# A change to a kernel

A Trainium2 kernel in raw Bass. Each change is traced through the code before it is run; then its result is given, and at the end why.

## The inputs

The reference program's inputs, by name, type and shape:

~~~text
L0_attn_x: float32 [2, 2048, 256]
L0_attn_means: float32 [8, 256]
L0_attn_prompt_weight: float32 [16, 256]
L0_attn_x_proj_weight: float32 [64, 256]
L0_attn_dt_projs_weight: float32 [256, 32]
L0_attn_dt_projs_bias: float32 [256]
L0_attn_A_logs: float32 [256, 16]
L0_attn_Ds: float32 [256]
L0_ffn_w_gate: float32 [256, 8]
L0_ffn_w1: float32 [8, 256, 512]
L0_ffn_w3: float32 [8, 256, 512]
L0_ffn_w2: float32 [8, 512, 256]
~~~

## The kernel

This version passes the check below. Parts that the changes do not touch are left out, as marked.

~~~python
from contextlib import ExitStack
import concourse.bass as bass
from concourse import mybir
F32 = mybir.dt.float32
U32 = mybir.dt.uint32
I32 = mybir.dt.int32
ALU = mybir.AluOpType
ACT = mybir.ActivationFunctionType
AX = mybir.AxisListType.X
P = 128
BATCH, LEN, D = 2, 2048, 256
TOK = BATCH * LEN
NT = TOK // P
KC = D // P
NB = 8
NS, DTR = 16, 32
NX = DTR + 2 * NS
E, H = 8, 512
HC = H // P
ROWW = D + 1
FT = (2 * TOK) // P + E - 1
FTP = FT + 1
CH = 512
NCH = TOK // CH
CPB = LEN // CH
TPC = CH // P
DG = 32
G = D // DG
NH = 4
RING = 4
SPI = G
SCAN_STEPS = (3, 4, 6, 7)
# ... lines 33 to 42 stand in the diff
    with ExitStack() as ctx:
        def sb(name, shape, dt=F32):
            return ctx.enter_context(nc.sbuf_tensor(name, shape, dt))
        def sem(name):
            return ctx.enter_context(nc.semaphore(name))
        def dram(name, shape):
            return nc.dram_tensor(name, shape, F32, kind="Internal").ap()
        xs_d = dram("xs_d", [TOK, D + 1])
# ... lines 51 to 57 stand in the diff
        dd = late[:, 0:2048].rearrange("p (s r c) -> p s r c", s=2, r=2)
        w1 = sb("w1", [P, E * KC * H])
        w3 = sb("w3", [P, E * KC * H])
        oh_b = [w3[:, h * GRP * 2 * FTP:(h + 1) * GRP * 2 * FTP].rearrange("p (t a j) -> p t a j", t=GRP, a=2)
                for h in range(HOT)]
        oh_a = [w3[:, 3456 + h * GRP * P:3456 + (h + 1) * GRP * P].rearrange("p (t j) -> p t j", t=GRP) for h in range(HOT)]
        spare = w3[:, 6528:7040]
# ... lines 65 to 72 left out
        w2x = sb("w2x", [P, NT * ROWW])
        w2 = w2x[:, 0:E * HC * D]
# ... lines 75 to 78 left out
        idb = sb("idb", [P, TPC], U32)
        ids = sb("ids", [P, NT], U32)
        state = sb("state", [P, G * NH])
        keep = sb("keep", [P, NCH + 1])
# ... lines 83 to 97 stand in the diff
        flat = ring[:, :, :, :].rearrange("p a b c -> p (a b c)")
        def prep_buffers(v, el1, osort):
            return dict(xsr=v[:, 0:TPC * (D + 1)].rearrange("p (t c) -> p t c", c=D + 1),
                        xd=v[:, 2056:2056 + CH // 2], el=[v[:, 2568:3080], el1],
                        dd=[v[:, 3080 + 1024 * h:4104 + 1024 * h].rearrange("p (k c) -> p k c", k=2) for h in range(KC)],
                        osort=osort)
        osort = [sb("osort0", [NB, CH])[:, :], sb("osort1", [NB, CH])[:, :]]
        prep = [prep_buffers(pool, late[:, 3072:3584], osort[0]),
                prep_buffers(flat, flat[:, 5128:5640], osort[1])]
        ut = [v.rearrange("p (k c) -> p k c", k=KC) for v in (pool[:, 1032:2056], flat[:, 1032:2056], flat[:, 6144:7168])]
# ... lines 108 to 115 left out
        pos_a = sb("pos_a", [P, NT], U32)
        xin = ring[:, :, :, :].rearrange("p a b c -> p (a b c)").rearrange("p (t c) -> p t c", c=D)
        tmp = bc[:, :, :, :, :].rearrange("p a b c d -> p (a b c d)")
        room = [[tmp, 0, 2 * 2 * NH * CH], [late, 0, 4096]]
        def cut(n, parts=P):
            r = room[0] if room[0][1] + n <= room[0][2] else room[1]
            a = r[1]
            r[1] += n
            assert r[1] <= r[2]
            return r[0][0:parts, a:a + n]
# ... lines 126 to 132 stand in the diff
        lgT = cut(P)
        nat = cut(D * 3 + 64)
        stats = cut(2 * TPC * 6).rearrange("p (t c) -> p t c", c=6)
        mv = cut(2 * TPC * 2).rearrange("p (t c) -> p t c", c=2)
# ... lines 137 to 186 left out
        pd = fb[1]
        pt = ps("pt", 512)
        py = ps("py", 512)
        pz = py
        rows_ps = [(fa[0][:, :], fb[0][:, :]), (pb[:, 0:512], pb[:, 512:1024])]
# ... lines 192 to 210 stand in the diff
            eng.sem_inc(S["passed"], 1)
        def unit_index(chunk, g):
            return chunk * G + g
        def expert_turn(c, s):
            scans = len([m for m in SCAN_STEPS if m <= s])
            if isinstance(c, int) and c == 0:
                return s
            return c * (SPI + TPC) + (s + scans - TPC)
        REST_TURN = SPI * NCH + TPC * (NCH - 1)
# ... lines 220 to 226 left out
        def _(sp):
# ... lines 228 to 230 left out
            with sp.Fori(1, NCH // 2) as i:
                for h in range(2):
                    sp.wait_ge(x_sem[h], 16 * i)
                    apart(sp)
                    sp.dma_start(xin[:, bass.ds(8 * i + 4 * h, TPC), :],
# ... lines 236 to 242 stand in the diff
                sp.dma_start(acc_v[q], xin[:, TPC * q:TPC * q + TPC, :]).then_inc(S["acc_put"], 16)
            for e in range(E):
                load_up(e, w1, w1_in)
            sp.wait_ge(S["pad_ready"], 1)
            sp.dma_start(xn_d[TOK:TOK + P, :], pad).then_inc(S["xn_put"], 16)
            xn_v = xn_d[0:TOK, :].rearrange("(q j p) d -> q p j d", p=P, j=TPC)
            for q in range(NCH):
                sp.wait_ge(S[f"ln_rows{q % 2}"], TPC * (q // 2 + 1))
                sp.dma_start(xn_v[q], row[:, TPC * q:TPC * q + TPC, 0:D]).then_inc(S["xn_put"], 16)
            xs_v = xs_d.rearrange("(q j p) c -> q p j c", p=P, j=TPC)
            def load_sorted(c):
                sp.wait_ge(S[f"xs_put{c // CPB}"], 16 * NT // BATCH)
                if c >= 2:
# ... lines 256 to 264 stand in the diff
                    sp.dma_start(dd_d[D * c + P * h:D * c + P * h + P, :],
                                 prep[c % 2]["dd"][h].rearrange("p k c -> p (k c)")).then_inc(S[f"dd_put{c % 2}{h}"], 16)
            def store_bc(c):
                sp.wait_ge(S["pr_xd"], c + 1)
# ... lines 269 to 279 stand in the diff
                    apart(sp)
                    sp.wait_ge(S["du_put"], unit_index(c, g) - 1)
                apart(sp)
                for q in range(P // DG):
                    sp.dma_start(dd[DG * q:DG * q + DG, g % 2, :, :].rearrange("p k c -> p (k c)"),
                                 dd_d[bass.ds(unit_index(c, g) * DG, DG), :]).then_inc(dd_in[g % 2], 16)
            def load_bc(c, parity, quarters=range(P // DG)):
                for q in quarters:
                    for r in range(2):
                        n = r * NS + NH * q
                        src = bc_d[bass.ds(c, 1), n:n + NH, :].rearrange("o n c -> o (n c)").to_broadcast([DG, NH * CH])
                        sp.dma_start(bc[DG * q:DG * q + DG, parity, r, :, :] if isinstance(parity, int) else
                                     bc[DG * q:DG * q + DG, bass.ds(parity, 1), r, :, :], src).then_inc(S["bc_in"], 16)
            def load_down(e):
                sp.dma_start(w2[:, e * HC * D:(e + 1) * HC * D].rearrange("p (k d) -> p k d", k=HC),
                             w2_in[e].rearrange("(k p) d -> p k d", p=P)).then_inc(S["w2_in"], 16)
            load_sorted(0)
            sp.wait_ge(S["acc_put"], 16 * NCH)
            sp.wait_ge(S["ln_rows0"], NT // 2)
            sp.wait_ge(S["ln_rows1"], NT // 2)
            load_sorted(1)
# ... lines 301 to 327 stand in the diff
                    load_bc(0, 0, [c - 2])
                if c == 3:
                    for h in range(KC):
                        sp.wait_ge(S[f"dd_put0{h}"], 16)
                    load_dd(0, 0)
                    load_dd(0, 1)
            for n in range(KC * 2):
# ... lines 335 to 344 stand in the diff
                        load_dd(c, s)
                    if s == 3:
                        if not isinstance(c, int):
                            sp.wait_ge(S["hc_done"], G * c)
                            apart(sp)
                        sp.wait_ge(S["bc_in"], 128 * (c + 1))
# ... lines 351 to 375 stand in the diff
            po.memset(ident[:, :], 0.0).then_inc(S["pool_step"], 1)
            po.memset(fold[:, :], 0.0).then_inc(S["pool_step"], 1)
            po.memset(tri, 1.0).then_inc(S["pool_step"], 1)
            po.wait_ge(S["pool_step"], 3)
            po.affine_select(out=ident[:, :], in_=ident[:, :], compare_op=ALU.not_equal, fill=1.0, base=0,
                             pattern=[[-1, P]], channel_multiplier=1).then_inc(S["pool_const"], 1)
            for q in range(P // DG):
                po.affine_select(out=fold[:, :], in_=fold[:, :], compare_op=ALU.not_equal, fill=1.0, base=-DG * q,
                                 pattern=[[-1, DG]], channel_multiplier=1).then_inc(S["pool_step"], 1)
# ... lines 385 to 387 left out
            po.iota(row_u.bitcast(I32)[:, :, D:D + 1], [[P, NT], [0, 1]], base=0, channel_multiplier=1).then_inc(S["pool_const"], 1)
# ... lines 389 to 393 left out
            po.iota(c512, [[CH, NCH]], base=0, channel_multiplier=0, allow_small_or_imprecise_dtypes=True).then_inc(S["pool_const"], 1)
            po.iota(iota512[:, :], [[1, CH]], base=0, channel_multiplier=0, allow_small_or_imprecise_dtypes=True).then_inc(S["pool_const"], 1)
            def scatter(dst, index, t, done):
                po.indirect_dma_start(dst[:, :], bass.IndirectOffsetOnAxis(ap=index[:, t:t + 1], axis=0),
                                      row[:, t, 0:dst.shape[1]], None).then_inc(done, 16)
            for i in range(NCH // 2):
                po.wait_ge(S["ln_stats"], i + 1)
                for t in range(2 * TPC * i + TPC, 2 * TPC * (i + 1)):
                    po.tensor_scalar(row[:, t, 0:D], xin[:, t, :], mean[:, t:t + 1], rstd[:, t:t + 1], ALU.subtract,
                                     ALU.mult).then_inc(S["ln_rows1"], 1)
            po.wait_ge(S["ln_rows1"], NT // 2)
            po.wait_ge(S["pad_ready"], 1)
            po.dma_start(out[TOK:TOK + P, :], pad).then_inc(S["added"], 16)
            po.wait_ge(S["pos_ready"], 1)
            po.wait_ge(S["ln_rows0"], NT // 2)
# ... lines 409 to 411 left out
            def gather(j, slot):
                fixed = isinstance(j, int)
                po.wait_ge(meta_in[slot % 2], 16 * (j // 2 + 1) if fixed else 8 * j + (16 if slot % 2 == 0 else 8))
                if not fixed:
                    apart(po)
                if not fixed or j >= 4:
                    po.wait_ge(S["xtr_done"], j - 3)
                if not fixed:
                    apart(po)
                po.indirect_dma_start(xr[slot % 4], None, xn_d[:, :],
                                      bass.IndirectOffsetOnAxis(ap=meta.bitcast(U32)[:, slot, 0:1], axis=0)).then_inc(xr_in[slot % 4], 16)
            po.wait_ge(S["xn_put"], 16 * (NCH + 1))
            po.wait_ge(S["pr_tr"], NCH - 1)
            po.wait_ge(S["pr_ids"], NCH - 1)
            gather(0, 0)
            gather(1, 1)
            for h in range(KC):
                po.wait_ge(S[f"dd_put0{h}"], 16 * NCH // 2)
            gather(2, 2)
            gather(3, 3)
            def add_expert(turn, j, slot, parity):
# ... lines 433 to 437 left out
                po.indirect_dma_start(out[:, :], bass.IndirectOffsetOnAxis(ap=meta.bitcast(U32)[:, slot, 0:1], axis=0),
                                      ye[:, parity, :], None, compute_op=ALU.add).then_inc(S["added"], 16)
# ... lines 440 to 448 left out
            def turn(c):
                for s in range(SPI):
# ... lines 451 to 453 left out
                    po.wait_ge(S["h_ready"], unit_index(c, s) + 1)
                    if not isinstance(c, int):
                        apart(po)
                    for half in range(2):
# ... lines 458 to 461 left out
                        ins = po.tensor_tensor(r, r, c_rows, ALU.mult)
                    ins.then_inc(S["hc_done"], 1)
# ... lines 464 to 467 left out
            for i, (kind, n) in enumerate(REST_ADDS):
                if kind == "expert":
                    if n + 4 < FT:
                        gather(n + 4, (n + 4) % SPI)
                    add_expert(REST_TURN + i, n, n % SPI, n % 2)
# ... lines 473 to 476 left out
        def _(ac):
            for group, name in ((((mnat, means_in), (pnat, prompt_in), (xpnat, xproj_in),
                                  (dtnat, dtw_in.rearrange("(k p) r -> p k r", p=P)),
# ... lines 480 to 486 stand in the diff
                for dst, src in group:
                    ac.dma_start(dst, src).then_inc(S[name], 16)
            ac.wait_ge(S["const_in"], 16 * CONST_LOADS)
# ... lines 490 to 492 left out
            ac.copy(xprojT[:, :, :].rearrange("p k c -> p (k c)"), pt[:, 0:128]).then_inc(S["small_cp"], 1)
            ac.copy(wg[:, :, 0:NB], pt[:, 128:144].rearrange("p (k r) -> p k r", k=KC)).then_inc(S["small_cp"], 1)
            ac.copy(mT, pt[:, 144:160].rearrange("p (k r) -> p k r", k=KC)).then_inc(S["small_cp"], 1)
            ac.copy(pT, pt[:, 160:192].rearrange("p (k r) -> p k r", k=KC)).then_inc(S["small_cp"], 1)
            for at in (0, NX):
                ac.copy(dtwT[at:at + DTR, :], pt[at:at + DTR, 192:448]).then_inc(S["small_cp"], 1)
            ac.wait_ge(S["ln_mm"], 2)
            ac.wait_ge(S["dve_const"], 1)
            ac.copy(cpT[:, DTR + NS:NX], py[0:NB, 0:NS]).then_inc(S["cp_ready"], 1)
            def deviation(i):
                ac.wait_ge(S["ln_var"], i + 1)
                ac.activation(sd, rt, ACT.Sqrt).then_inc(S["ln_sd"], 1)
            deviation(0)
            for q in range(NCH):
# ... lines 507 to 509 left out
                for k, src in enumerate((fa[q % 2], fb[q % 2])):
                    ac.copy(xnT[:, q % 2, k, :], src[:, :]).then_inc(S["ln_ev"], 1)
# ... lines 512 to 514 left out
                ac.copy(lgT, pt[:, 0:P]).then_inc(S["ln_lgt"], 1)
            ac.wait_ge(S["sqrt_v"], 1)
            ac.activation(rn, var, ACT.Sqrt, scale=float(D)).then_inc(S["sqrt_done"], 1)
# ... lines 518 to 520 left out
            ac.wait_ge(S["const2_in"], 16 * CONST2_LOADS)
            ac.activation(aneg[:, :], aneg[:, :], ACT.Exp).then_inc(S["aneg_exp"], 1)
            def take_u(c):
                ac.wait_ge(S["pr_tr"], c + 1)
# ... lines 525 to 531 stand in the diff
                xd = prep[c % 2]["xd"]
                ac.wait_ge(S["pr_x"], c + 1)
                if c >= 2:
# ... lines 535 to 537 left out
                ac.copy(xd, x_ps[c % 2]).then_inc(S["pr_xd"], 1)
# ... lines 539 to 554 left out
            def exps(c, g):
                u = unit_index(c, g)
                ac.wait_ge(dd_in[g % 2], 64 * (c * (G // 2) + g // 2 + 1))
                if isinstance(c, int) and c == 0 and g == 0:
                    for h in range(KC):
                        ac.wait_ge(S[f"dd_put1{h}"], 16 * NCH // 2)
                    ac.wait_ge(S["pr_re"], KC * NCH)
                if not (isinstance(c, int) and c == 0 and g < RING):
                    ac.wait_ge(S["sum_done"], u - RING + 1)
                for n in range(NH):
                    ins = ac.activation(ring[:, g % RING, n, :], dd[:, g % 2, 0, :], ACT.Exp,
                                        scale=aneg[:, NH * g + n:NH * g + n + 1])
                ins.then_inc(S["exp_done"], 1)
            def put_du(c, g):
                if not (isinstance(c, int) and c == 0 and g == 0):
                    ac.wait_ge(S["dbu_done"], 2 * unit_index(c, g))
                ac.copy(pd[:, :], dd[:, g % 2, 1, :]).then_inc(S["du_put"], 1)
            def take_y(c, g, last=False):
                u = unit_index(c, g)
                ac.wait_ge(S["ytr_done"], u + 1)
                if not last:
                    ac.wait_ge(S["sum_done"], u + 2)
                if g == 0 and not (isinstance(c, int) and c == 0):
                    ac.wait_ge(S["yb_done"], c)
                ac.copy(ya[:, :, DG * g:DG * g + DG], pz[:, 384:512].rearrange("p (j d) -> p j d", j=TPC)).then_inc(S["ya_done"], 1)
            def hand_over(c):
                ac.wait_ge(S["ya_done"], G * (c + 1))
                ac.wait_ge(S["added"], landed(expert_turn(c, SCAN_STEPS[-1]) - 1))
                ac.copy(idb[:, :], ids[:, bass.ds(c * TPC, TPC)]).then_inc(S["idb_done"], 1)
                ac.wait_ge(S["idb_done"], c + 1)
                ac.copy(yb[:, :, :].rearrange("p t c -> p (t c)"), ya[:, :, :].rearrange("p t c -> p (t c)")).then_inc(S["yb_done"], 1)
            def take_sum(c, g):
                u = unit_index(c, g)
                ac.wait_ge(S["sum_done"], u + 1)
                if not (isinstance(c, int) and c == 0 and g == 0):
                    ac.wait_ge(S["ytr_done"], u)
                ac.copy(y1[:, :], pz[:, 256:384]).then_inc(S["y1_done"], 1)
            def weigh(g):
                ac.wait_ge(S["oh_b_done"], g + 1)
                for t in range(GRP):
                    at = GRP * g + t
# ... lines 596 to 607 stand in the diff
                softplus_abs(c)
                softplus_exp(c)
                if c + 1 < NCH:
# ... lines 611 to 619 stand in the diff
            def evac_ht(j):
                ac.wait_ge(S["htr_done"], j + 1)
                ac.copy(ht, pt[:, :]).then_inc(S["ht_done"], 1)
            def evac_y(j, parity, slot, turn):
                ac.wait_ge(S["w2_done"], j + 1)
                if turn is not None:
                    ac.wait_ge(S["added"], landed(turn))
                ac.activation(ye[:, parity, :], py[:, 0:D], ACT.Copy, scale=meta[:, slot, 1:2]).then_inc(S["ye_done"], 1)
# ... lines 628 to 631 left out
            def take_units(c, k):
# ... lines 633 to 639 left out
                elif not (isinstance(c, int) and c == 0):
                    take_sum(c - 1, k + G - 2)
            def turn(c):
                exps(c, 0)
                for s in range(SPI):
                    j = SPI * c + 1 + s
                    tanh(j, (s + 1) % 2)
                    put_du(c, s)
# ... lines 648 to 654 stand in the diff
                        hand_over(c - 1)
                    evac_y(j - 1, s % 2, s, expert_turn(c, s - 2) if s >= 2 else
# ... lines 657 to 662 stand in the diff
            def turn_of(j):
                return REST_TURN + REST_ADDS.index(("expert", j)) if j >= SPI * NCH else expert_turn(NCH - 1, j - SPI * (NCH - 1))
            for j in REST:
                tanh(j, j % 2)
                evac_ht(j - 1)
                if j - REST[0] < 3:
# ... lines 669 to 675 stand in the diff
            evac_ht(FT - 1)
            evac_y(FT - 1, (FT - 1) % 2, (FT - 1) % SPI, turn_of(FT - 3))
        @block.vector
        def _(ve):
            chained = [0]
            def link(ins, base=0):
                chained[0] += 1
                ins.then_inc(S["chain"], 1)
                ve.wait_ge(S["chain"], base + chained[0])
            ve.memset(wg[:, :, 2 * NB:DG], 0.0)
            ve.memset(pad, 0.0).then_inc(S["pad_ready"], 1)
# ... lines 687 to 691 left out
            ve.wait_ge(S["const_in"], 16 * CONST_LOADS)
            ve.tensor_tensor_reduce(mjunk, mnat, mnat, 1.0, 0.0, ALU.mult, ALU.add, msum).then_inc(S["norm_sq"], 1)
# ... lines 694 to 696 left out
            ve.tensor_scalar(mnrm, mnat, mrec, None, ALU.mult).then_inc(S["norm_ready"], 1)
            before_ln = chained[0]
            LN_LINKS = 7
            with ve.Fori(0, NCH // 2) as i:
                base = i * LN_LINKS
                q8 = 2 * TPC * i
                for h in range(2):
                    ve.wait_ge(x_sem[h], 16 * (i + 1))
                    for t in range(TPC * h, TPC * h + TPC):
                        ins = ve.bn_stats(stats[:, t, :], xin[:, bass.ds(q8 + t, 1), :].rearrange("p o d -> p (o d)"))
                link(ins, base)
                apart(ve)
                for t in range(2 * TPC):
                    ins = ve.bn_aggr(mv[:, t, :], stats[:, t, :])
# ... lines 711 to 713 left out
                ve.tensor_scalar(rt, mv[:, :, 1], EPS_LN, None, ALU.add).then_inc(S["ln_var"], 1)
                ve.wait_ge(S["ln_var"], i + 1)
                ve.wait_ge(S["ln_sd"], i + 1)
# ... lines 717 to 720 left out
                link(ve.tensor_tensor(rs, rs, sd, ALU.mult), base)
                ve.tensor_copy(rstd[:, bass.ds(q8, 2 * TPC)], rs).then_inc(S["ln_stats"], 1)
                for t in range(TPC):
                    ve.tensor_scalar(row[:, bass.ds(q8 + t, 1), 0:D].rearrange("p o d -> p (o d)"),
                                     xin[:, bass.ds(q8 + t, 1), :].rearrange("p o d -> p (o d)"),
                                     mv[:, t, 0:1], rs[:, t:t + 1], ALU.subtract, ALU.mult).then_inc(S["ln_rows0"], 1)
            assert chained[0] - before_ln == LN_LINKS
            chained[0] = before_ln + LN_LINKS * (NCH // 2)
            ve.wait_ge(S["ln_rows0"], NT // 2)
# ... lines 730 to 738 stand in the diff
            def over_t(v):
                return v.rearrange("p (o k) -> p o k", o=1).to_broadcast([P, NT, NB])
            def first_largest(src, top, onehot):
                link(ve.tensor_reduce(top, src, AX, ALU.max))
                link(ve.tensor_tensor(eq, src, over_k(top), ALU.is_equal))
                link(ve.tensor_tensor(eq, eq, over_t(km8), ALU.mult))
# ... lines 745 to 783 left out
            ve.tensor_tensor(prf[:, 1, :], pr, mx, ALU.mult).then_inc(S["probs_ready"], 1)
# ... lines 785 to 823 left out
            ve.tensor_scalar(aneg[:, :], aneg[:, :], -1.0, None, ALU.mult).then_inc(S["aneg_exp"], 1)
            def one_hots(g):
                at = GRP * g % NT
# ... lines 827 to 833 left out
                ve.tensor_tensor(oh_b[g % HOT][:, :, 0, :], oh_b[g % HOT][:, :, 1, :],
                                 idp1[:, at:at + GRP].rearrange("p (t o) -> p t o", o=1).to_broadcast(shape),
                                 ALU.mult).then_inc(S["oh_b_done"], 1)
# ... lines 837 to 844 left out
                ve.tensor_copy(tab[:, :, 1], inv[:, 1, :]).then_inc(S["tab_ready"], 1)
# ... lines 846 to 906 left out
            def silu(j, parity):
# ... lines 908 to 912 left out
                ve.scalar_tensor_tensor(s, s, 0.5, fb[0][:, :], ALU.mult, ALU.mult).then_inc(S["silu_done"], 1)
            silu(0, 0)
            def turn(c):
                ve.wait_ge(S["bc_in"], 128 * (c + 1))
# ... lines 917 to 925 left out
        def _(pe):
            pe.wait_ge(S["const_in"], 16 * CONST_LOADS)
            pe.wait_ge(S["pool_const"], 1)
            pe.wait_ge(S["norm_ready"], 1)
            for k in range(KC):
# ... lines 931 to 935 left out
                for at in (0, NX):
                    ins = pe.matmul(pt[at:at + DTR, 192 + P * k:192 + P * k + P], dtnat[:, k, :], ident[:, :], start=True,
                                    stop=True, tile_position=(0, at))
            ins.then_inc(S["small_tr"], 1)
            pe.wait_ge(S["small_cp"], 6)
            for k in range(KC):
                ins = pe.matmul(py[0:NB, 0:NS], mT[:, k, :], pT[:, k, :], start=(k == 0), stop=(k == KC - 1))
            ins.then_inc(S["ln_mm"], 2)
            pe.wait_ge(S["cp_ready"], 1)
            def turn_tokens(q):
# ... lines 946 to 948 left out
                for t in range(TPC):
                    pe.wait_ge(S[f"ln_rows{h}"], TPC * (q // 2) + t + 1)
                    for k, dst in enumerate((fa[h], fb[h])):
                        ins = pe.transpose(dst[:, P * t:P * t + P], row[:, TPC * q + t, P * k:P * k + P], ident[:, :])
                ins.then_inc(S["ln_tr"], 1)
# ... lines 954 to 957 left out
            for q in range(NCH):
# ... lines 959 to 963 left out
                for k in range(KC):
                    for t in range(TPC):
                        ins = pe.matmul(pt[DG * t:DG * t + DG, 0:P], wg[:, k, :], xnT[:, q % 2, k, P * t:P * t + P],
                                        start=(k == 0), stop=(k == KC - 1), tile_position=(0, DG * t))
                ins.then_inc(S["ln_mm"], 1)
# ... lines 969 to 976 left out
            def turn_rows(c):
# ... lines 978 to 982 left out
                else:
                    pe.wait_ge(S["pr_ut"], KC * (c - 1))
                for t in range(TPC):
                    for k in range(KC):
                        ins = pe.transpose(rows_ps[c % 2][k][:, P * t:P * t + P], prep[c % 2]["xsr"][:, t, P * k:P * k + P],
                                           ident[:, :])
                ins.then_inc(S["pr_tr"], 1)
            def project(c):
                buf = prep[c % 2]
                pe.wait_ge(S["pr_ut"], KC * (c + 1))
# ... lines 993 to 996 left out
                for k in range(KC + 1):
                    lhs, rhs = (xprojT[:, k, :], ut[c % 3][:, k, :]) if k < KC else (cpT[:, :], buf["osort"])
                    for to, tokens in halves:
                        ins = pe.matmul(x_ps[c % 2][to, :], lhs, rhs[:, tokens], start=(k == 0), stop=(k == KC),
                                        tile_position=(0, to.start))
                ins.then_inc(S["pr_x"], 1)
            def project_delta(c):
                pe.wait_ge(S["pr_xd"], c + 1)
                for turn, done in ((0, "pr_dh"), (1, "pr_dp")):
                    for h in range(KC):
                        n = (h + turn) % 2
                        at = NX * n
                        if turn == 0 and c:
                            pe.wait_ge(S["pr_re"], KC * (c - 1) + h + 1)
                        if turn == 1:
                            pe.wait_ge(S[f"pr_dh{h}"], c + 1)
                        pe.matmul(delta_ps[h][:, CH // 2 * n:CH // 2 * n + CH // 2], dtwT[at:at + DTR, P * h:P * h + P],
                                  prep[c % 2]["xd"][at:at + DTR, :], start=True, stop=True,
# ... lines 1015 to 1031 stand in the diff
                pe.wait_ge(S["y1_done"], u + 1)
                if not (isinstance(c, int) and c == 0 and g == 0):
                    pe.wait_ge(S["ya_done"], u)
                pe.transpose(pz[:, 384:512], y1[:, :], ident[:, :]).then_inc(S["ytr_done"], 1)
            def invert(g):
                pe.wait_ge(S["oh_a_done"], g + 1)
                pe.wait_ge(S["oh_p_done"], g + 1)
                for t in range(GRP):
                    ins = pe.matmul(py[:, 0:2 * FTP], oh_a[g % HOT][:, t, :], oh_b[g % HOT][:, t, :, :].rearrange("p a j -> p (a j)"),
                                    start=(g == 0 and t == 0), stop=(g == NGRP - 1 and t == GRP - 1))
                ins.then_inc(S["inv_step"], 1)
# ... lines 1043 to 1046 left out
            for c in range(NCH):
                project(c)
                if c == 0:
                    invert(NGRP - 1)
# ... lines 1051 to 1053 left out
            def turn_x(slot, landed, bank=pt):
                pe.wait_ge(xr_in[slot], landed)
                for k in range(KC):
                    ins = pe.transpose(bank[:, P * k:P * k + P], xr[slot][:, P * k:P * k + P], ident[:, :])
                ins.then_inc(S["xtr_done"], 1)
# ... lines 1059 to 1071 stand in the diff
                pe.wait_ge(S["silu_done"], j + 1)
# ... lines 1073 to 1091 stand in the diff
                    turn_y(c, k - 3)
                elif not (isinstance(c, int) and c == 0):
                    turn_y(c - 1, k + G - 3)
                if k >= 2:
                    if not (isinstance(c, int) and c == NCH):
                        fold_states(c, k - 2)
                elif not (isinstance(c, int) and c == 0):
                    fold_states(c - 1, k + G - 2)
            def units_read(c, k):
                first = isinstance(c, int) and c == 0
                if not (first and k < 3):
                    pe.wait_ge(S["ya_done"], G * c + k - 2)
                if not (first and k < 2):
                    pe.wait_ge(S["y1_done"], min(G * NCH, G * c + k - 1) if isinstance(c, int) else G * c + k - 1)
            def turn(c):
# ... lines 1107 to 1113 stand in the diff
                    fold_units(c, s)
# ... lines 1115 to 1130 stand in the diff
                if j - REST[0] < 3:
                    fold_units(NCH, j - REST[0])
                if j + 1 < FT:
                    after_scan = j - REST[0] >= 3
                    if after_scan:
                        pe.wait_ge(S["ya_done"], G * NCH)
                    else:
                        pe.wait_ge(S["ht_done"], j)
# ... lines 1139 to 1150 stand in the diff
def kernel(**inputs):
    import numpy as _np
    import concourse.bacc as _bacc
    from concourse import mybir as _mybir
# ... lines 1155 to 1168 left out
~~~

## The check

Each version is built for the chip and then run in the instruction-level simulator with its race detector on. The run must end, and the outputs must be finite and agree with the reference within bounds. A version can fail by a data race, a semaphore race, a deadlock, NaN or inf, wrong values, a read of memory that it has not written, or a refusal by the build. The simulator fills memory that was never written with NaN and refuses most reads of bytes that still belong to an earlier tile.

## Change 1, to the kernel above

~~~diff
--- before.py
+++ after.py
@@ -33,10 +33,11 @@
 REST_SCAN_STEPS = (1, 2, 3, 4)
 assert len(SCAN_STEPS) == TPC and SCAN_STEPS[-1] == SPI - 1
 REST = range(SPI * NCH + 1, FT)
-CONST_LOADS, CONST2_LOADS = 5, 6 + G
+CONST_LOADS, CONST2_LOADS = 5, 8
 GRP = 8
 NGRP = 2 * NT // GRP
 HOT = 3
+EARLY = 2
 EPS_LN, EPS_NORM = 1e-5, 1e-12
 BIG = 3.0e38
 def program(nc, x_in, means_in, prompt_in, xproj_in, dtw_in, dtb_in, alog_in, ds_in, gate_in, w1_in, w3_in, w2_in, out):
@@ -51,7 +52,6 @@
         xn_d = dram("xn_d", [TOK + P, D])
         bc_d = dram("bc_d", [NCH, 2 * NS, CH])
         dd_d = dram("dd_d", [NCH * D, 2 * CH])
-        u_d = dram("u_d", [NCH * D, CH])
         ring = sb("ring", [P, RING, NH, CH])
         bc = sb("bc", [P, 2, 2, NH, CH])
         late = sb("late", [P, 2 * 2 * CH + 2 * TPC * D])
@@ -83,15 +83,15 @@
         aneg = sb("aneg", [P, G * NH])
         ident = sb("ident", [P, P])
         fold = sb("fold", [P, DG])
-        skip = sb("skip", [DG, D])
+        skip = sb("skip", [P, D])
+        dcol = sb("dcol", [P, KC])
         y1 = sb("y1", [P, P])
         meta = sb("meta", [P, SPI, 2])
         tab = sb("tab", [P, FTP, 2])
         etab = sb("etab", [1, FTP], I32)
         pool = sb("pool", [P, 5128])
         xr = [pool[:, at:at + D] for at in (0, 256, 3072, 3328)]
-        ug = pool[0:DG, 3584:4608].rearrange("p (s c) -> p s c", s=2)
-        xt = pool[:, 512:1024].rearrange("p (s c) -> p s c", s=2)
+        xt = [pool[:, at:at + D] for at in (512, 768, 3584, 3840)]
         sg = pool[:, 1024:2048].rearrange("p (s c) -> p s c", s=2)
         ht = pool[:, 2048:2560]
         ye = pool[:, 2560:3072].rearrange("p (s c) -> p s c", s=2)
@@ -126,7 +126,6 @@
         xnT = cut(2 * KC * CH).rearrange("p (s k c) -> p s k c", s=2, k=KC)
         lg = cut(NT * 16).rearrange("p (t c) -> p t c", c=16)
         pad = cut(D)
-        dcol = cut(G, DG)
         ones = cut(2 * NB * NT)
         tri = cut(P)
         wg = cut(KC * DG).rearrange("p (k c) -> p k c", k=KC)
@@ -192,19 +191,18 @@
         x_ps = [fa[1][:, 0:CH // 2], fa[1][:, CH // 2:CH]]
         inv = py[:, 0:2 * FTP].rearrange("p (a j) -> p a j", a=2)
         delta_ps = [fb[1], pt]
-        names = """passed x_in0 x_in1 const_in const2_in pad_ready xn_put w13_in w2_in ln_stats ln_var ln_sd ln_rows0 ln_rows1
+        names = """passed x_in0 x_in1 const_in const2_in pad_ready xn_put w1_in w3_in w2_in ln_stats ln_var ln_sd ln_rows0 ln_rows1
         ln_tr ln_ev ln_mm ln_lgt ln_back skip_ready acc_put pool_const dve_const small_tr small_cp cp_ready norm_sq
         norm_sqrt norm_ready sqrt_v sqrt_done chain masks_ready ranks_ready gap_ready exp_gap probs_ready pos_ready
         ffn_pos_ready pool_step xs_put0 xs_put1 oh_a_done oh_e_done oh_b_done oh_p_done inv_step tab_ready aneg_exp xs_in0 xs_in1 pr_tr pr_ut pr_os pr_x
         pr_xd pr_dp0 pr_dp1 pr_dh0 pr_dh1 pr_ab pr_ex pr_ln pr_de pr_du bc_put0 bc_put1 dd_put00 dd_put01 dd_put10
-        dd_put11 u_put0 u_put1 u_put2 ug_in0 ug_in1 pr_ids pr_re bc_in dd_in0 dd_in1 exp_done du_put dbu_done scan_done h_ready hc_done sum_done y1_done
+        dd_put11 pr_ids pr_re bc_in dd_in0 dd_in1 exp_done du_put dbu_done scan_done h_ready hc_done sum_done y1_done
         ytr_done ya_done yb_done idb_done meta_in0 meta_in1 xr_in0 xr_in1 xr_in2 xr_in3 xtr_done xt_done a_done b_done tanh_done s1_done silu_done
         htr_done ht_done w2_done ye_done added""".split()
         S = {n: sem(n) for n in names}
         x_sem = [S["x_in0"], S["x_in1"]]
         dd_in = [S["dd_in0"], S["dd_in1"]]
         xr_in = [S[f"xr_in{k}"] for k in range(4)]
-        ug_in = [S["ug_in0"], S["ug_in1"]]
         meta_in = [S["meta_in0"], S["meta_in1"]]
         block = ctx.enter_context(nc.Block())
         def apart(eng):
@@ -236,7 +234,7 @@
                                  x_v[bass.ds(2 * i + h, 1), :, :, :].rearrange("o p j d -> (o p) j d")).then_inc(x_sem[h], 16)
             def load_up(e, w, src):
                 sp.dma_start(w[:, e * KC * H:(e + 1) * KC * H].rearrange("p (k h) -> p k h", k=KC),
-                             src[e].rearrange("(k p) h -> p k h", p=P)).then_inc(S["w13_in"], 16)
+                             src[e].rearrange("(k p) h -> p k h", p=P)).then_inc(S["w1_in" if w is w1 else "w3_in"], 16)
             acc_v = out[0:TOK, :].rearrange("(q j p) d -> q p j d", p=P, j=TPC)
             for q in range(NCH):
                 sp.wait_ge(x_sem[q % 2], 16 * (q // 2 + 1))
@@ -256,9 +254,6 @@
                     sp.wait_ge(S["pr_tr"], c - 1)
                     sp.wait_ge(S["pr_ids"], c - 1)
                 sp.dma_start(prep[c % 2]["xsr"], xs_v[c]).then_inc(S[f"xs_in{c % 2}"], 16)
-            def store_u(c):
-                sp.wait_ge(S["pr_ut"], KC * (c + 1))
-                sp.dma_start(u_d[D * c:D * c + D, :].rearrange("(k p) t -> p k t", p=P), ut[c % 3]).then_inc(S[f"u_put{c % 3}"], 16)
             def store_dd(c):
                 for h in range(KC):
                     sp.wait_ge(S["pr_du"], KC * c + h + 1)
@@ -269,11 +264,6 @@
                 for n in range(2):
                     sp.dma_start(bc_d[c][:, CH // 2 * n:CH // 2 * n + CH // 2],
                                  prep[c % 2]["xd"][NX * n + DTR:NX * n + NX, :]).then_inc(S[f"bc_put{c % 2}"], 16)
-            def load_u(c, g):
-                if not (isinstance(c, int) and c == 0 and g < 2):
-                    sp.wait_ge(S["sum_done"], unit_index(c, g) - 1)
-                    apart(sp)
-                sp.dma_start(ug[:, g % 2, :], u_d[bass.ds(unit_index(c, g) * DG, DG), :]).then_inc(ug_in[g % 2], 16)
             def load_dd(c, g):
                 if not (isinstance(c, int) and c == 0 and g < 2):
                     sp.wait_ge(S["exp_done"], unit_index(c, g) - 1)
@@ -301,27 +291,26 @@
             def load_meta(j, slot, parity):
                 sp.dma_start(meta[:, slot, :], tab[:, bass.ds(j, 1), :].rearrange("p o c -> p (o c)")).then_inc(meta_in[parity], 16)
             load_sorted(2)
-            store_u(0)
             store_bc(0)
             for c in range(NCH):
                 if c + 3 < NCH:
                     load_sorted(c + 3)
                 if c + 1 < NCH:
-                    store_u(c + 1)
                     store_bc(c + 1)
                 store_dd(c)
-                if c == 0:
+                if c == NCH // 2 - 1:
+                    sp.wait_ge(S["tab_ready"], 1)
+                    for j in range(4):
+                        if j >= 2:
+                            sp.wait_ge(meta_in[j % 2], 16)
+                        load_meta(j, j, j % 2)
                     for h in range(2):
                         sp.wait_ge(S[f"xs_put{h}"], 16 * NT // BATCH)
                     sp.wait_ge(S["xn_put"], 16 * (NCH + 1))
                     sp.wait_ge(S["inv_step"], NGRP)
-                    sp.wait_ge(S["tab_ready"], 1)
-                    for j in range(5):
-                        if j >= 2:
-                            sp.wait_ge(meta_in[j % 2], 16 * (j // 2))
-                        load_meta(j, j, j % 2)
-                load_down(c)
-                load_up(c, w3, w3_in)
+                if NCH // 2 <= c < NCH // 2 + EARLY:
+                    load_up(c - NCH // 2, w3, w3_in)
+                    load_down(c - NCH // 2)
                 if c == 2:
                     sp.wait_ge(S["bc_put0"], 32)
                 if 2 <= c < 2 + P // DG:
@@ -335,10 +324,6 @@
                 sp.wait_ge(S[f"dd_put{n // 2}{n % 2}"], 16 * NCH // 2)
             for n in range(2):
                 sp.wait_ge(S[f"bc_put{n}"], 32 * NCH // 2)
-            for n in range(3):
-                sp.wait_ge(S[f"u_put{n}"], 16 * ((NCH - 1 - n) // 3 + 1))
-            load_u(0, 0)
-            load_u(0, 1)
             def turn(c):
                 for s in range(SPI):
                     if not (isinstance(c, int) and s < 2):
@@ -351,25 +336,26 @@
                         if not isinstance(c, int):
                             apart(sp)
                     j = SPI * c + 1 + s
-                    sp.wait_ge(S["xtr_done"], j + 2)
+                    sp.wait_ge(S["xtr_done"], j + 1)
                     if not isinstance(c, int):
                         apart(sp)
-                    sp.wait_ge(meta_in[(s + 1) % 2], 16 * (SPI // 2 * c + (s + 3) // 2 + 1))
+                    sp.wait_ge(meta_in[s % 2], 16 * (SPI // 2 * c + (s + 2) // 2 + 1))
                     if not isinstance(c, int):
                         apart(sp)
-                    load_meta(j + 4, (s + 5) % SPI, (s + 1) % 2)
-                    if not (isinstance(c, int) and s < 2):
-                        load_u(c, s)
+                    load_meta(j + 3, (s + 4) % SPI, s % 2)
                     if 3 <= s < 3 + P // DG:
                         load_bc((c + 1) % NCH, (c + 1) % 2, [s - 3])
+                    if isinstance(c, int) and s + EARLY < E:
+                        load_up(s + EARLY, w3, w3_in)
+                        load_down(s + EARLY)
             turn(0)
             with sp.Fori(1, NCH) as c:
                 turn(c)
             for j in REST:
-                if j + 4 < FT:
-                    sp.wait_ge(S["xtr_done"], j + 2)
-                    sp.wait_ge(meta_in[j % 2], 16 * ((j + 2) // 2 + 1))
-                    load_meta(j + 4, (j + 4) % SPI, j % 2)
+                if j + 3 < FT:
+                    sp.wait_ge(S["xtr_done"], j + 1)
+                    sp.wait_ge(meta_in[(j + 3) % 2], 16 * ((j + 1) // 2 + 1))
+                    load_meta(j + 3, (j + 3) % SPI, (j + 3) % 2)
             sp.wait_ge(S["bc_in"], 128 * (NCH + 1))
         @block.gpsimd
         def _(po):
@@ -480,7 +466,7 @@
                                   (wg[:, :, NB:2 * NB], gate_in.rearrange("(k p) e -> p k e", p=P))), "const_in"),
                                 ((*((dtb[:, k:k + 1], dtb_in[P * k:P * k + P].rearrange("(p o) -> p o", o=1))
                                     for k in range(KC)),
-                                  *((dcol[:, g:g + 1], ds_in[DG * g:DG * g + DG].rearrange("(p o) -> p o", o=1)) for g in range(G)),
+                                  *((dcol[:, k:k + 1], ds_in[P * k:P * k + P].rearrange("(p o) -> p o", o=1)) for k in range(KC)),
                                   *((aneg[DG * q:DG * q + DG, :].rearrange("p (g n) -> p g n", g=G),
                                      alog_in.rearrange("(g d) (q n) -> q d g n", d=DG, n=NH)[q])
                                     for q in range(P // DG))), "const2_in")):
@@ -525,7 +511,6 @@
                 if c >= 3:
                     ac.wait_ge(S["pr_x"], c - 2)
                     ac.wait_ge(S["pr_du"], KC * (c - 2))
-                    ac.wait_ge(S[f"u_put{c % 3}"], 16 * (c // 3))
                 for k in range(KC):
                     ac.copy(ut[c % 3][:, k, :], rows_ps[c % 2][k]).then_inc(S["pr_ut"], 1)
             def take_x(c):
@@ -596,12 +581,11 @@
                     ins = ac.activation(oh_b[g % HOT][:, t, 1, :], oh_b[g % HOT][:, t, 1, :], ACT.Copy,
                                         scale=prf[:, at // NT, at % NT:at % NT + 1])
                 ins.then_inc(S["oh_p_done"], 1)
-            for g in range(NGRP - 2):
+            for g in range(NGRP - 1):
                 weigh(g)
             take_u(0)
-            weigh(NGRP - 2)
+            weigh(NGRP - 1)
             take_x(0)
-            weigh(NGRP - 1)
             for c in range(NCH):
                 if c + 1 < NCH:
                     take_u(c + 1)
@@ -611,9 +595,9 @@
                     take_x(c + 1)
                 softplus_ln(c)
             ac.wait_ge(S["aneg_exp"], 2)
-            def evac_xt(j, parity, bank=pt):
+            def evac_xt(j, slot, bank=pt):
                 ac.wait_ge(S["xtr_done"], j + 1)
-                ac.copy(xt[:, parity, :], bank[:, 0:D]).then_inc(S["xt_done"], 1)
+                ac.copy(xt[slot], bank[:, 0:D]).then_inc(S["xt_done"], 1)
             def tanh(j, parity):
                 ac.wait_ge(S["a_done"], j + 1)
                 ac.activation(sg[:, parity, :], fa[parity][:, :], ACT.Tanh, scale=0.5).then_inc(S["tanh_done"], 1)
@@ -648,7 +632,7 @@
                     evac_ht(j - 1)
                     take_units(c, s)
                     ac.wait_ge(S["b_done"], j)
-                    evac_xt(j + 1, s % 2)
+                    evac_xt(j + 1, (s + 2) % 4)
                     if s + 1 < SPI:
                         exps(c, s + 1)
                     if s == 2 and not isinstance(c, int):
@@ -657,6 +641,8 @@
                            None if isinstance(c, int) else expert_turn(c - 1, SPI - 1) - (1 - s))
             for n in range(2):
                 ac.wait_ge(S[f"bc_put{n}"], 32 * NCH // 2)
+            for h in range(KC):
+                ac.wait_ge(S[f"dd_put0{h}"], 16 * NCH // 2)
             turn(0)
             with ac.Fori(1, NCH) as c:
                 turn(c)
@@ -669,7 +655,7 @@
                     take_units(NCH, j - REST[0])
                 if j + 1 < FT:
                     ac.wait_ge(S["b_done"], j)
-                    evac_xt(j + 1, (j + 1) % 2, pd if j - REST[0] >= 3 else pt)
+                    evac_xt(j + 1, (j + 1) % 4, pd if j - REST[0] >= 3 else pt)
                 if j - REST[0] == 2:
                     hand_over(NCH - 1)
                 evac_y(j - 1, (j - 1) % 2, (j - 1) % SPI, turn_of(j - 3))
@@ -730,9 +716,8 @@
             ve.engine_nop().then_inc(S["sqrt_v"], 1)
             ve.wait_ge(S["const2_in"], 16 * CONST2_LOADS)
             ve.wait_ge(S["pool_const"], 1)
-            ve.tensor_tensor(skip[:, :].rearrange("p (g d) -> p g d", g=G),
-                             ident[0:DG, 0:DG].rearrange("p (o d) -> p o d", o=1).to_broadcast([DG, G, DG]),
-                             dcol.rearrange("p (g o) -> p g o", o=1).to_broadcast([DG, G, DG]), ALU.mult).then_inc(S["skip_ready"], 1)
+            for k in range(KC):
+                ve.tensor_scalar(skip[:, P * k:P * k + P], ident[:, :], dcol[:, k:k + 1], None, ALU.mult).then_inc(S["skip_ready"], 1)
             ve.wait_ge(S["ln_rows1"], NT // 2)
             def over_k(v):
                 return v.rearrange("p (t o) -> p t o", o=1).to_broadcast([P, NT, NB])
@@ -1015,17 +1000,13 @@
                                   tile_position=(at, 0)).then_inc(S[f"{done}{h}"], 1)
             def fold_states(c, g):
                 u = unit_index(c, g)
-                pe.wait_ge(ug_in[g % 2], 16 * (c * (G // 2) + g // 2 + 1))
                 pe.wait_ge(S["hc_done"], u + 1)
                 if not (isinstance(c, int) and c == 0 and g == 0):
                     pe.wait_ge(S["y1_done"], u)
                 for n in range(NH):
                     for q in range(TPC):
-                        pe.matmul(pz[DG * q:DG * q + DG, 256:384], fold[:, :], ring[:, g % RING, n, P * q:P * q + P],
-                                  start=(n == 0), stop=False, tile_position=(0, DG * q))
-                for q in range(TPC):
-                    ins = pe.matmul(pz[DG * q:DG * q + DG, 256:384], skip[:, DG * g:DG * g + DG], ug[:, g % 2, P * q:P * q + P],
-                                    start=False, stop=True, tile_position=(0, DG * q))
+                        ins = pe.matmul(pz[DG * q:DG * q + DG, 256:384], fold[:, :], ring[:, g % RING, n, P * q:P * q + P],
+                                        start=(n == 0), stop=(n == NH - 1), tile_position=(0, DG * q))
                 ins.then_inc(S["sum_done"], 1)
             def turn_y(c, g):
                 u = unit_index(c, g)
@@ -1059,13 +1040,19 @@
             def expert_of(j):
                 apart(pe)
                 return pe.value_load(etab[0:1, bass.ds(j, 1)], min_val=0, max_val=E - 1)
-            def up(j, parity, e):
+            def expert_landed(name, j, e):
+                if isinstance(j, int) and j <= SPI:
+                    pe.wait_ge(S[name], e * 16 + 16)
+                    apart(pe)
+            def up(j, parity, e, slot):
                 pe.wait_ge(S["xt_done"], j + 1)
                 for w, dst, done in ((w1, fa[parity], S["a_done"]), (w3, fb[0], S["b_done"])):
-                    if w is w3 and not (isinstance(j, int) and j == 0):
-                        pe.wait_ge(S["silu_done"], j)
+                    if w is w3:
+                        expert_landed("w3_in", j, e)
+                        if not (isinstance(j, int) and j == 0):
+                            pe.wait_ge(S["silu_done"], j)
                     for k in range(KC):
-                        ins = pe.matmul(dst[:, :], xt[:, parity, P * k:P * k + P],
+                        ins = pe.matmul(dst[:, :], xt[slot][:, P * k:P * k + P],
                                         w[:, bass.ds(e * (KC * H) + H * k, H)], start=(k == 0), stop=(k == KC - 1))
                     ins.then_inc(done, 1)
             def turn_h(j, parity):
@@ -1073,19 +1060,23 @@
                 for k in range(HC):
                     ins = pe.transpose(pt[:, P * k:P * k + P], sg[:, parity, P * k:P * k + P], ident[:, :])
                 ins.then_inc(S["htr_done"], 1)
-            def down(j, e):
+            def down(j, e, slot):
+                for k in range(KC):
+                    pe.matmul(py[:, P * k:P * k + P], xt[slot][:, P * k:P * k + P], skip[:, P * k:P * k + P], start=(k == 0),
+                              stop=False)
+                expert_landed("w2_in", j, e)
                 pe.wait_ge(S["ht_done"], j + 1)
                 for k in range(HC):
                     ins = pe.matmul(py[:, 0:D], ht[:, P * k:P * k + P],
-                                    w2[:, bass.ds(e * (HC * D) + D * k, D)], start=(k == 0), stop=(k == HC - 1))
+                                    w2[:, bass.ds(e * (HC * D) + D * k, D)], start=False, stop=(k == HC - 1))
                 ins.then_inc(S["w2_done"], 1)
             pe.wait_ge(S["pr_de"], KC * NCH)
             pe.wait_ge(S["pr_xd"], NCH)
-            pe.wait_ge(S["w13_in"], 16 * 2 * E)
+            pe.wait_ge(S["w1_in"], 16 * E)
+            pe.wait_ge(S["skip_ready"], KC)
             pe.wait_ge(S["tab_ready"], 1)
-            pe.wait_ge(S["skip_ready"], 1)
             turn_x(0, 16)
-            up(0, 0, expert_of(0))
+            up(0, 0, expert_of(0), 0)
             turn_x(1, 16)
             def fold_units(c, k):
                 if k >= 3:
@@ -1107,7 +1098,7 @@
                 e_down, e_up = expert_of(SPI * c), expert_of(SPI * c + 1)
                 for s in range(SPI):
                     j = SPI * c + 1 + s
-                    up(j, (s + 1) % 2, e_up)
+                    up(j, (s + 1) % 2, e_up, (s + 1) % 4)
                     e_next = expert_of(j + 1) if s + 1 < SPI else None
                     turn_h(j - 1, s % 2)
                     pe.wait_ge(S["ye_done"], j)
@@ -1115,16 +1106,16 @@
                     pe.wait_ge(S["ht_done"], j)
                     turn_x((s + 2) % 4, 16 * (SPI // 4 * c + (s + 2) // 4 + 1))
                     units_read(c, s)
-                    if isinstance(c, int) and s == 0:
-                        pe.wait_ge(S["w2_in"], 16 * E)
-                    down(j - 1, e_down)
+                    down(j - 1, e_down, s % 4)
                     e_down, e_up = e_up, e_next
             turn(0)
+            pe.wait_ge(S["w3_in"], 16 * E)
+            pe.wait_ge(S["w2_in"], 16 * E)
             with pe.Fori(1, NCH) as c:
                 turn(c)
             e_down, e_up = expert_of(REST[0] - 1), expert_of(REST[0])
             for j in REST:
-                up(j, j % 2, e_up)
+                up(j, j % 2, e_up, j % 4)
                 e_next = expert_of(j + 1) if j + 1 < FT else None
                 turn_h(j - 1, (j - 1) % 2)
                 pe.wait_ge(S["ye_done"], j)
@@ -1139,12 +1130,12 @@
                     turn_x((j + 1) % 4, 16 * ((j + 1) // 4 + 1), pd if after_scan else pt)
                 if j - REST[0] < 3:
                     units_read(NCH, j - REST[0])
-                down(j - 1, e_down)
+                down(j - 1, e_down, (j - 1) % 4)
                 e_down, e_up = e_up, e_next
             pe.wait_ge(S["ht_done"], FT - 1)
             turn_h(FT - 1, (FT - 1) % 2)
             pe.wait_ge(S["ye_done"], FT)
-            down(FT - 1, e_down)
+            down(FT - 1, e_down, (FT - 1) % 4)
 _INS = ["L0_attn_x", "L0_attn_means", "L0_attn_prompt_weight", "L0_attn_x_proj_weight", "L0_attn_dt_projs_weight",
         "L0_attn_dt_projs_bias", "L0_attn_A_logs", "L0_attn_Ds", "L0_ffn_w_gate", "L0_ffn_w1", "L0_ffn_w3", "L0_ffn_w2"]
 _OUTS = [((TOK + P, D), "float32")]
~~~

### Trace

1. Hunks in order.
- Constants: CONST2_LOADS becomes 8; EARLY = 2 is new.
- u_d removed. skip becomes [128,256]; dcol becomes its own [128,2] buffer; ug removed. xt becomes four slots at pool 512, 768, 3584 and 3840.
- The dcol cut (8 columns) is removed from the room. Semaphores: w13_in splits into w1_in and w3_in; u_put* and ug_in* go.
- sp: store_u and load_u go. The meta prologue loads 4 tiles. The waits on xs_put, xn_put, inv_step and tab_ready move from c=0 to c=3. w3/w2 loads for experts 0 and 1 come at c=4 and 5, and for 2..7 inside turn(0). load_meta runs one tile later.
- ac: const loads, the u_put wait removed, weigh reordered, xt slots by j%4, dd_put0h waits added.
- ve: skip is built as two diagonals. pe: the skip term leaves fold_states and enters down; expert_landed is added; slot arguments are added.

2. Const count: dtb gives 2, dcol 2, aneg 4, so 8 loads and 128. That matches CONST2_LOADS. skip_ready receives one increment per k, and pe waits for KC = 2. Each tensor_scalar is SBUF to SBUF with a [P,1] scalar, which is legal. SBUF grows by 8 bytes of dcol before padding; the total cannot be formed from the printed lines.

3. Does the new start/stop pattern in down destroy sums? k=0 has start=True on py[:,0:128], clearing the bits of the whole bank. k=1 has start=False on columns 128..255; the bits there are clear, so it overwrites. The four ht matmuls then add over 0:256. This agrees with the per-element written-bit rule in the Trainium skill's PSUM page. fold_states (columns 256:384) has closed its group before down, since fold_units precedes it in PE order. The old down also cleared this bank at k=0. ACT reads of pz are held off by units_read, which stands before down. In REST after the scan, `ya_done >= G*NCH` covers them. The skip matmuls do come ahead of the ht_done wait, but the py reader is guarded by `ye_done`, waited before.

4. xt slots. In turn(c), j = 8c+1+s: evac_xt(j+1) uses (s+2)%4, up(j) uses (s+1)%4, and down(j-1) uses s%4; all equal tile%4. Overwriting slot (j+1)%4 needs down(j-3) finished. evac_xt waits `xtr_done >= j+2`, which is turn_x(j+1) in PE iteration j. down(j-3) was issued in iteration j-2, and matmuls complete in program order per the Trainium skill's TensorE page. For j=65 the slots are 2, 1, 0, which also agree. Slots 2 and 3 cover pool 3584:4096, inside prep[0] dd (3080:4104). The new ac waits on dd_put0h for 16*NCH//2 = 64 before turn(0) close that. The first two tiles use 512:1024, the old bytes.

5. Skip arithmetic: fold_states used D times the sorted normalized rows once per token. Now each routed copy adds D*xn scaled by `meta[:, slot, 1:2]`. The result is equal only if a token's two weights sum to one. The lines forming prf are mostly left out, so nothing is concluded against it.

6. Meta. Prologue j=0..3 gives each parity 32. turn(0), s=0: wait meta_in[0] >= 32, load tile 4 in slot 4. s=2: wait 48. c=1, s=0: wait 16*(4+1+1) = 96, with parity-0 loads of tiles 0,2,4,6,8,10, which is 96. Last turn: j=64 loads 67. REST j=65: loads 68, waits 16*(33+1) = 544, against 34 earlier even tiles, 544. Load m waits xtr_done m-2, from m = 5 on as before, and gather(4) needs only load 4 and xtr_done 1. No cycle appears.

7. The moved waits. Does anything between c=0 and c=3 overwrite what they protected? load_down and load_up(w3) start at c=4, after them, so row and the one-hots are safe. load_bc(0,0,[0]) runs at c=2 and writes tmp[0:4096] on partitions 0..31. Cuts: xnT 0:2048, lg 2048:2560, pad 2560:2816. So pad is overwritten. Its reader `sp.dma_start(xn_d[TOK:TOK + P, :], pad)` counts in xn_put, which sp formerly waited for at c=0. Now sp waits for xn_put at c=3 only. The po wait on xn_put stands after the scatters and before the gathers, and sp at c=2 consumes nothing printed that follows it. This is a possible data race. However, the other pad reader, `po.dma_start(out[TOK:TOK + P, :], pad)`, also has no printed completion wait ahead of load_bc, so how such a read is ordered rests on left-out lines (409 to 411) or on the queue. A later completed descriptor implies that an earlier one on the same ring has finished reading, which weakens this one.

8. The expert waits. load_up(e, w3) increments w3_in by 16 for e=0 at c=4, e=1 at c=5, e=2 at turn(0) s=0, and so on up to e=7 at s=5. Total 128. Nothing on sp waits for w3_in or w2_in between them. pe waits `S[name] >= e*16 + 16` for tiles j <= 8. For e=0 that is 16. Can other increments meet it? Load 1 is issued without load 0 having been waited for, and the sixteen engines finish independently. Twelve from load 0 and four from load 1 would make 16. The Trainium skill's DMA page says exactly this of two DMAs in flight on one semaphore: the count can be filled by the later DMA's early completions.

9. Does another wait order them? sp in turn(0) s=0 waits `xtr_done >= 2`, s=1 `xtr_done >= 3`. The first comes from turn_x(1), which follows PE waits of w3_in >= 16 at most while e is 0, so it does not prove that load 1 landed. The bc_in, meta_in and dd waits are on other DMAs, though of the same queue, so what they show of loads 0 and 1 is left open. For e=1 (wait 32), loads 2 and 3 may be out as well. w2_in has the same shape. By contrast, meta_in splits by parity and waits for 16 before its second load, dd_in and bc_in wait before reuse, and w13_in was waited for only at its full 256. The new partial waits have no such line on w3_in or w2_in itself.

10. Could the wait hang instead? With tiles sorted by expert, tiles 0..8 need few experts, and load e is issued at s=e-2. turn(0) weight loads wait for earlier tiles and, from s=2 on, for earlier scan units. Full waits of 128 after turn(0) match 8 loads each. No hang is found.

11. Weighing. PSUM, slots, meta counts and constants close. The likely fault is w3_in and w2_in: several DMAs feed one semaphore and pe waits on intermediate values on every schedule. The pad overwrite is earlier in time but depends on how queued reads are treated. The forecast is a semaphore race, with a data race on pad as the next likely.

Verdict before the run: it fails with a semaphore race (chance of passing: 30 in 100).

### Result

The version passed the check. It also gave the right result on a Trainium2 chip.

## Why change 1 passed

A near version failed with a data race:

~~~text
PsumBankConflict: PSUM bank conflict (core 0): Activation READ(py) and the earlier PE WRITE(py) both use PSUM bank 7, partitions 0-31, and nothing orders them: the earlier instruction is PE instruction #428 and engine Activation is only synchronized with PE instructions through #426.
Prior Instruction I-4171 :  PE Matmult out=[dt.float32@py_set+128:[[512, 128], [1, 128]]] in=[dt.float32@skip_set+128:[[256, 128], [1, 128]], dt.float32@pool_set+640:[[5128, 128], [1, 128]]] start_tensor_calc=False stop_tensor_calc=False tile_size=(128, 128) tile_position=(0, 0) 
[cut]
~~~

From that version to this one (the hunks that bear on the fault; 6 others are left out):

~~~diff
--- before.py
+++ after.py
@@ -92,5 +92,5 @@
         pool = sb("pool", [P, 5128])
         xr = [pool[:, at:at + D] for at in (0, 256, 3072, 3328)]
-        xt = pool[:, 512:1024].rearrange("p (s c) -> p s c", s=2)
+        xt = [pool[:, at:at + D] for at in (512, 768, 3584, 3840)]
         sg = pool[:, 1024:2048].rearrange("p (s c) -> p s c", s=2)
         ht = pool[:, 2048:2560]
@@ -633,5 +633,5 @@
                     take_units(c, s)
                     ac.wait_ge(S["b_done"], j)
-                    evac_xt(j + 1, s % 2)
+                    evac_xt(j + 1, (s + 2) % 4)
                     if s + 1 < SPI:
                         exps(c, s + 1)
@@ -642,4 +642,6 @@
             for n in range(2):
                 ac.wait_ge(S[f"bc_put{n}"], 32 * NCH // 2)
+            for h in range(KC):
+                ac.wait_ge(S[f"dd_put0{h}"], 16 * NCH // 2)
             turn(0)
             with ac.Fori(1, NCH) as c:
@@ -1059,9 +1061,8 @@
                     ins = pe.transpose(pt[:, P * k:P * k + P], sg[:, parity, P * k:P * k + P], ident[:, :])
                 ins.then_inc(S["htr_done"], 1)
-            def skip_rows(parity):
+            def down(j, e, slot):
                 for k in range(KC):
-                    pe.matmul(py[:, P * k:P * k + P], xt[:, parity, P * k:P * k + P], skip[:, P * k:P * k + P], start=(k == 0),
+                    pe.matmul(py[:, P * k:P * k + P], xt[slot][:, P * k:P * k + P], skip[:, P * k:P * k + P], start=(k == 0),
                               stop=False)
-            def down(j, e):
                 expert_landed("w2_in", j, e)
                 pe.wait_ge(S["ht_done"], j + 1)
@@ -1098,14 +1099,13 @@
                 for s in range(SPI):
                     j = SPI * c + 1 + s
-                    up(j, (s + 1) % 2, e_up)
+                    up(j, (s + 1) % 2, e_up, (s + 1) % 4)
                     e_next = expert_of(j + 1) if s + 1 < SPI else None
                     turn_h(j - 1, s % 2)
                     pe.wait_ge(S["ye_done"], j)
                     fold_units(c, s)
-                    skip_rows(s % 2)
                     pe.wait_ge(S["ht_done"], j)
                     turn_x((s + 2) % 4, 16 * (SPI // 4 * c + (s + 2) // 4 + 1))
                     units_read(c, s)
-                    down(j - 1, e_down)
+                    down(j - 1, e_down, s % 4)
                     e_down, e_up = e_up, e_next
             turn(0)
@@ -1122,5 +1122,4 @@
                 if j - REST[0] < 3:
                     fold_units(NCH, j - REST[0])
-                skip_rows((j - 1) % 2)
                 if j + 1 < FT:
                     after_scan = j - REST[0] >= 3
@@ -1132,11 +1131,10 @@
                 if j - REST[0] < 3:
                     units_read(NCH, j - REST[0])
-                down(j - 1, e_down)
+                down(j - 1, e_down, (j - 1) % 4)
                 e_down, e_up = e_up, e_next
             pe.wait_ge(S["ht_done"], FT - 1)
             turn_h(FT - 1, (FT - 1) % 2)
             pe.wait_ge(S["ye_done"], FT)
-            skip_rows((FT - 1) % 2)
-            down(FT - 1, e_down)
+            down(FT - 1, e_down, (FT - 1) % 4)
 _INS = ["L0_attn_x", "L0_attn_means", "L0_attn_prompt_weight", "L0_attn_x_proj_weight", "L0_attn_dt_projs_weight",
         "L0_attn_dt_projs_bias", "L0_attn_A_logs", "L0_attn_Ds", "L0_ffn_w_gate", "L0_ffn_w1", "L0_ffn_w3", "L0_ffn_w2"]
~~~

`pz = py`, so ACT's `take_y` and `take_sum` read the bank into which the new skip matmuls write. The easiest place to break was therefore where those matmuls stand on PE.

The near version issued `skip_rows(s % 2)` right after `fold_units(c, s)`, before `units_read(c, s)`. The message names a Matmult from `skip_set+128` and `pool_set+640` into `py_set+128`. That is the k = 1 matmul of `skip_rows(0)`. ACT was synchronized only through #426, the writer is #428. The read is likely the copy of `pz[:, 384:512]` or `pz[:, 256:384]`; the message does not say which. The columns differ, but the message's rule goes by bank and partitions, and the skill's PSUM page likewise makes different addresses in one bank and quadrant collide.

Here the matmuls open `down`, after `units_read`, whose `ya_done >= G*c+k-2` and `y1_done >= G*c+k-1` cover every read of units already folded. After the scan, `pe.wait_ge(S["ya_done"], G * NCH)` does so.

The move makes `xt` live past `turn_x`: with two slots `evac_xt(j + 1)` could overwrite tile j-1 before `down(j - 1)`. Four slots push that to tile j-3, whose `down` PE issued earlier. The new slots at 3584 and 3840 lie in `prep[0]["dd"]`; ACT's `dd_put0{h}` waits for 64 close that.

The trace in hindsight. Steps 8 and 9 decided the forecast. They quoted "`S[name] >= e*16 + 16`" with several weight loads in flight, and took the DMA page's statement about early completions filling a count as something the checker must report. It reported nothing; likely because PE waits for `pr_de`, which DVE raises behind its wait on the `dd_put1` stores queued after load 0, before the first partial wait, and sp waits for the later `dd_put` stores before load 2. By the skill page the hazard stays where no such wait comes first: one right chip run does not exclude it.

Step 7 left `pad` half open. The same page says a later completed descriptor implies an earlier one has finished reading. sp stores `pad` before `load_sorted(0)`, both over 128 partitions, and `store_bc` waits for `pr_xd`, which depends on the sorted rows; so the order with sp's store is likely closed. po's own read of `pad` is issued on another queue, and this argument does not reach it.

Step 10 assumed that early tiles "need few experts". If empty experts made tile 0 need expert 6, its load, behind `xtr_done >= 6`, would never be issued, since `up(0)` stands before `turn_x(1)`: not run.

Steps 3 and 4 named the real risks and closed them correctly.

To carry over. When a matmul is added to a PSUM bank that another engine also reads, check that it stands after the waits for those reads, and that its operand slots outlive the later position. A partial wait on a semaphore shared by DMAs in flight is a chip hazard by the skill page, unless other waits put the counted DMAs first, as the `dd_put` waits do here.
